# A change to a kernel

A Trainium2 kernel in raw Bass. Each change is traced through the code before it is run; then its result is given, and at the end why.

## The inputs

From the reference program:

~~~python
kernel_name = 'mk_recurrent_d1_jaxref_r4_ee35cf'
_drawn_inputs = setup_inputs
def setup_inputs(seed: int=0):
    np.random.seed(seed)
    _w = jnp.asarray
    def _L0_attn_setup():
        import jax, jax.numpy as jnp
        import numpy as np
        N_HEADS = 16
        ROPE_BASE = 10000.0
        def _rope(x):
            B, L, H, Dh = x.shape
            half = Dh // 2
            inv_freq = 1.0 / ROPE_BASE ** (jnp.arange(0, half, dtype=jnp.float32) / half)
            ang = jnp.arange(L, dtype=jnp.float32)[:, None] * inv_freq[None, :]
            cos = jnp.concatenate([jnp.cos(ang), jnp.cos(ang)], axis=-1).astype(x.dtype)
            sin = jnp.concatenate([jnp.sin(ang), jnp.sin(ang)], axis=-1).astype(x.dtype)
            cos = cos[None, :, None, :]
            sin = sin[None, :, None, :]
            x1, x2 = (x[..., :half], x[..., half:])
            rot = jnp.concatenate([-x2, x1], axis=-1)
            return x * cos + rot * sin
        key = jax.random.key(seed)
        k1, k2, k3 = jax.random.split(key, 3)
        B, L, D = (2, 512, 256)
        x = jax.random.normal(k1, (B, L, D), dtype=jnp.float32)
        w_qkv = jax.random.normal(k2, (3 * D, D), dtype=jnp.float32) * D ** (-0.5)
        w_out = jax.random.normal(k3, (D, D), dtype=jnp.float32) * D ** (-0.5)
        return {'x': x, 'w_qkv': w_qkv, 'w_out': w_out}
    _L0_attn_in = _L0_attn_setup()
    def _L0_ffn_setup():
        import jax, jax.numpy as jnp
        import numpy as np
        B, S, H, E, D = (4, 1024, 256, 8, 64)
        key = jax.random.key(seed)
        k0, k1, k2, k3, k4 = jax.random.split(key, 5)
        scale_h = 1.0 / np.sqrt(H)
        scale_d = 1.0 / np.sqrt(D)
        return {'x': jax.random.normal(k0, (B, S, H), dtype=jnp.float32), 'gate_w': jax.random.normal(k1, (E, H), dtype=jnp.float32) * scale_h, 'wg': jax.random.normal(k2, (E, H, D), dtype=jnp.float32) * scale_h, 'wu': jax.random.normal(k3, (E, H, D), dtype=jnp.float32) * scale_h, 'wd': jax.random.normal(k4, (E, D, H), dtype=jnp.float32) * scale_d}
    _L0_ffn_in = _L0_ffn_setup()
    _d = {'L0_attn_x': _L0_attn_in['x'], 'L0_attn_w_qkv': _L0_attn_in['w_qkv'], 'L0_attn_w_out': _L0_attn_in['w_out'], 'L0_ffn_gate_w': _L0_ffn_in['gate_w'], 'L0_ffn_wg': _L0_ffn_in['wg'], 'L0_ffn_wu': _L0_ffn_in['wu'], 'L0_ffn_wd': _L0_ffn_in['wd']}
    _x0 = _d['L0_attn_x']
    _d['L0_attn_x'] = jax.random.normal(jax.random.fold_in(jax.random.key(seed), 1), (2, 2048, 256), dtype=_x0.dtype)
    del _x0
    return _d
def setup_inputs(seed=0):
    import zlib
    import numpy as np
    out = dict(_drawn_inputs(seed))
    spreads = {}
    factors = {}
    for name, (base, spread) in spreads.items():
        noise = np.random.default_rng([zlib.crc32(name.encode()), seed]).standard_normal(out[name].shape)
        drawn = base * np.exp(spread * noise) if base else spread * noise
        out[name] = jnp.asarray(drawn.astype(out[name].dtype))
    for name, factor in factors.items():
        out[name] = (out[name] * factor).astype(out[name].dtype)
    return out
~~~

## The kernel

This version passes the check below. Parts that the changes do not touch are left out, as marked.

~~~python
import concourse.bass as bass
from concourse import mybir
from contextlib import ExitStack
def layer_kernel(nc, x_in, w_in, wout_in, wg_in, wu_in, wd_in, rope_in, ident_in, rank_in, out):
    F32, BF16, F32R = mybir.dt.float32, mybir.dt.bfloat16, mybir.dt.float32r
    ALU, ACT, AX = mybir.AluOpType, mybir.ActivationFunctionType, mybir.AxisListType
    B, L, D = 2, 2048, 256
    H, DH = 16, 16
    E, DE = 8, 64
    P = 128
    NT = B * L // P
    GT = 4
    NG = NT // GT
    W = GT * P
    KC = D // P
    KB = L // P
    XCUT = (0, GT, 2 * GT, 4 * GT, NT)
# ... lines 18 to 31 left out
    SC = 11
    FB = 3
# ... lines 34 to 38 left out
    NPART = 2
# ... lines 40 to 44 left out
    NH = B * H
# ... lines 46 to 48 left out
    NC = B * KC
    NR = 4
    CP = NH // 2 // NC
    LOADS = 6
    CUTS = 4
# ... lines 54 to 59 left out
    GROUPS = ((0, 1), (1, 2), (2, 4))
# ... lines 61 to 65 left out
    with ctx:
        def sb(name, shape, dt=F32):
            return ctx.enter_context(nc.sbuf_tensor(name, shape, dt))
        def sem(name):
            return ctx.enter_context(nc.semaphore(name))
# ... lines 71 to 93 left out
        def cut(shape, dt=F32):
            n = 1
            for s in shape:
                n *= s
            words = n * (2 if dt == BF16 else 4) // 4
            flat = arena[:, at[0]:at[0] + words]
            at[0] += words
            assert at[0] <= ARENA
            if dt == BF16:
                flat = flat.bitcast(BF16)
            if len(shape) == 1:
                return flat
            names = "abcd"[:len(shape)]
            return flat.rearrange(f"p ({' '.join(names)}) -> p {' '.join(names)}", **dict(zip(names, shape)))
# ... lines 108 to 118 left out
        onum = cut([NC, L])
        orec = cut([L])
        HEADS_AT = at[0]
        assert HEADS_AT >= GROUPS_END
# ... lines 123 to 130 left out
        assert at[0] <= HEADS_AT
        at[0] = HEADS_AT
        most = [cut([KB, len(GROUPS)]) for _ in range(2)]
        most_early = most[0].rearrange("p t c -> p (t c)")[:, 0:2 * KB].rearrange("p (t u) -> p t u", u=2)
        best_m = cut([KB])
        mpart = cut([NPART * KB])
        mrow = cut([NPART * KB])
        spread = [cut([L // P]) for _ in range(2)]
        wo_sb = cut([KC, D])
        res_at = at[0]
        down_up = [turn[:, i * 8:(i + 1) * 8, :].rearrange("p t w -> p (t w)") for i in range(2)]
        hr = [turn[:, 16 + 2 * i:18 + 2 * i, :].rearrange("p t w -> p (t w)") for i in range(2)]
        hu = [turn[:, 20 + 2 * i:22 + 2 * i, :].rearrange("p t w -> p (t w)") for i in range(2)]
        prob = [cut([L]) for _ in range(2)]
        prob += [x_sb[:, i * KB // 2:(i + 1) * KB // 2, :].rearrange("p t d -> p (t d)") for i in range(2)]
        pst = [prob[i].rearrange("p (m t) -> p m t", m=NM) for i in range(2)]
        after_prob, at[0] = at[0], res_at
        res = [cut([2, D]) for _ in range(NR)]
        assert at[0] <= after_prob
        at[0] = after_prob
        vst = [cut([KB, 32]) for _ in range(2)]
        osb = [cut([W]) for _ in range(2)]
        zeros_at = at[0]
        zeros = cut([ZR, D])
        after_zeros, at[0] = at[0], zeros_at
        hit = cut([NT, E])
        won = cut([NT, E])
        best_l = cut([NT])
        pos_f = cut([NT])
        expert_f = cut([NE])
        ends = [cut([2 * E]) for _ in range(2)]
        off = cut([E])
        assert at[0] <= after_zeros
        at[0] = after_zeros
        held = [cut([KB + NT, E]) for _ in range(2)]
        past_end = held[1].rearrange("p t e -> p (t e)")[:, 0:NE * (E - 1)].rearrange("p (i e) -> p i e", e=E - 1)
        own_b = cut([E], BF16)
        counts = cut([2 * E])
        tile_no = cut([NE])
        places = cut([FP])
# ... lines 171 to 176 stand in the diff
        x_loaded = [sem(f"x_loaded{i}") for i in range(len(XCUT) - 1)]
        ident_loaded = sem("ident_loaded")
        first_loaded = sem("first_loaded")
        weights_loaded = sem("weights_loaded")
        stats_done = sem("stats_done")
        dve_step = sem("dve_step")
        var_ready = sem("var_ready")
        std_ready = sem("std_ready")
        norm_ready = sem("norm_ready")
        xn_ready = sem("xn_ready")
        xt_done = sem("xt_done")
        xt_out = sem("xt_out")
        qkv_done = sem("qkv_done")
        qkv_out = sem("qkv_out")
        rotated = sem("rotated")
        rope_done = sem("rope_done")
        pt_done = sem("pt_done")
        hi_out = sem("hi_out")
        pt_out = sem("pt_out")
        parts_stored = [sem(f"parts_stored{i}") for i in range(2)]
        wo_loaded = sem("wo_loaded")
        rows_zeroed = sem("rows_zeroed")
        pool_step = sem("pool_step")
        route_step = sem("route_step")
        won_ready = sem("won_ready")
        off_ready = sem("off_ready")
        own_ready = sem("own_ready")
        counts_done = sem("counts_done")
        counts_out = sem("counts_out")
        expert_ready = sem("expert_ready")
        rows_sorted = sem("rows_sorted")
        expert_weights = sem("expert_weights")
        pads_zeroed = sem("pads_zeroed")
        xs_loaded = [sem(f"xs_loaded{i}") for i in range(XR)]
        xs_turned = sem("xs_turned")
        xs_out = sem("xs_out")
        hid_done = sem("hid_done")
        relu_done = sem("relu_done")
        hu_ready = sem("hu_ready")
        inter_ready = sem("inter_ready")
        inter_turned = sem("inter_turned")
        inter_out = sem("inter_out")
        down_staged = sem("down_staged")
        y_done = sem("y_done")
        y_out = sem("y_out")
        y_stored = [sem(f"y_stored{i}") for i in range(XR)]
        gate_ready = sem("gate_ready")
        first_ones = sem("first_ones")
        turn_ready = sem("turn_ready")
        table_set = sem("table_set")
        consts_ready = sem("consts_ready")
        a_loaded = [sem(f"a_loaded{i}") for i in range(2)]
        half_loaded = sem("half_loaded")
        e_scored = sem("e_scored")
        e_reduced = sem("e_reduced")
# ... lines 232 to 237 stand in the diff
        exp_done = [sem(f"exp_done{i}") for i in range(8)]
        pv_done = [sem(f"pv_done{i}") for i in range(2)]
        v_staged = [sem(f"v_staged{i}") for i in range(2)]
        o_out = [sem(f"o_out{i}") for i in range(2)]
        o_stored = [sem(f"o_stored{i}") for i in range(2)]
        spread_in = [sem(f"spread_in{i}") for i in range(2)]
        rec_ready = [sem(f"rec_ready{i}") for i in range(2)]
        rec_stored = [sem(f"rec_stored{i}") for i in range(2)]
        chunk_loaded = sem("chunk_loaded")
        chunk_weighed = sem("chunk_weighed")
        last_weighed = sem("last_weighed")
        last_stored = sem("last_stored")
        x_back = sem("x_back")
        sums_spread = sem("sums_spread")
        sum_rows_ready = sem("sum_rows_ready")
        proj_done = sem("proj_done")
        res_ready = [sem(f"res_ready{i}") for i in range(NR)]
        res_stored = [sem(f"res_stored{i}") for i in range(NR)]
        PSTORES = 16 * NPART * 2
        NW = 2
        NP = NH // 2
        BENDS = (25, 89)
        def banks_of_pair():
            oldest_first, banks = list(range(NBB)), []
            for n in range(2 * KB * QT):
                banks.append(oldest_first.pop(1 if n in BENDS else 0))
                oldest_first.append(banks[-1])
            return banks
        BANKS = banks_of_pair()
        assert BANKS[:NBB] == [BANKS[(n - NBB) % len(BANKS)] for n in range(NBB)]
        PAIR_BUSES = [BANKS.count(i) for i in range(NBB)]
        NB2 = KB // 2
        ENDT = KB // 2
        SETUP_STEPS = 7 * (len(XCUT) - 1)
        from_one = [*pv_done, *exp_done, *o_out, *o_stored, *a_reduced, *spread_in, *rec_stored]
        counters_set = sem("counters_set")
        def past(n):
            return n + 1
# ... lines 276 to 278 left out
        def last_head(pi, s):
            return isinstance(pi, int) and pi == NP - 1 and s == 1
# ... lines 281 to 284 left out
        def b_before(pi, s, kb, c):
            bank = b_bank(pi, s, kb, c)
            if last_head(pi, s):
                pairs, now = (NP - 1) * BANKS.count(bank), BANKS[:KB * QT] + LAST_BANKS[:kb * QT + c]
            else:
                pairs, now = pi * PAIR_BUSES[bank], BANKS[:place_in_pair(s, kb, c)]
            return pairs + now.count(bank)
        block = ctx.enter_context(nc.Block())
        def stack_loads(eng, head, qstack, kstack, base, done, cols=slice(0, L)):
            rows = bass.ds(head * DH, DH)
            for i, (q_part, k_part) in enumerate(((0, 0), (0, 1), (1, 0))):
                at = base + i * DH
# ... lines 297 to 299 left out
        def _(sp):
# ... lines 301 to 307 left out
            for p in range(NT // 2):
# ... lines 309 to 317 left out
                if p == NT // 8 - 1:
# ... lines 319 to 321 left out
                    for base in (ABASE, 0):
                        stack_loads(sp, 0, qs[0], ks[0], base, half_loaded, slice(0, L // 2))
# ... lines 324 to 332 left out
            def load_a(head, s):
                stack_loads(sp, head, qs[s], ks[s], ABASE, a_loaded[s])
            def load(head, s):
                stack_loads(sp, head, qs[s], ks[s], 0, loaded[s])
            def shift(head, s):
                sp.wait_ge(mrow_ready, head + 1)
                for q in range(4):
                    sp.dma_start(qs[s][KR:KS, :].rearrange("a (t q i) -> a t q i", q=4, i=32)[:, :, q, :],
                                 mrow[32 * q:32 * (q + 1), :]).then_inc(shift_loaded[s], 16)
                    if isinstance(head, int) and head == NH - 1:
                        sp.dma_start(qs[s][ABASE + KR:ABASE + KS, :].rearrange("a (t q i) -> a t q i", q=4, i=32)[:, :, q, :],
                                     mrow[32 * q:32 * (q + 1), :]).then_inc(shift_loaded[s], 16)
            def store_sums(head, s, pi):
                sp.wait_ge(o_out[s], past(pi + 1))
                sp.wait_ge(rec_stored[s], past(pi * 16))
                sp.dma_start(spread[s], osb[s][0:P:32, :]).then_inc(spread_in[s], 16)
                for c in range(QT):
                    sp.dma_start(onum_d[bass.ds(head * DH, DH), c * W:(c + 1) * W],
                                 osb[s][32 * c + 1:32 * c + 1 + DH, :]).then_inc(o_stored[s], 16)
            def store_inverse(head, s, pi):
                sp.wait_ge(rec_ready[s], pi + 1 + s)
                sp.dma_start(orec_d[bass.ds(head, 1), :].rearrange("h (c t) -> (h c) t", t=L // P),
                             spread[s]).then_inc(rec_stored[s], 16)
            def store_last():
                sp.wait_ge(last_weighed, 1)
                for c in range(QT):
                    sp.dma_start(onum[P - DH:P, NC - 1, c * W:(c + 1) * W],
                                 osb[1][32 * c + 1:32 * c + 1 + DH, :]).then_inc(last_stored, 16)
            def load_head(head, s):
                rows, m = slice(P - 2 * DH, P - DH), NC - 1
                sp.wait_ge(o_stored[s], past(16 * QT * NP))
                sp.dma_start(onum[rows, m, :], onum_d[head * DH:(head + 1) * DH, :]).then_inc(chunk_loaded, 16)
                sp.wait_ge(rec_stored[s], past(16 * NP))
                src = orec_d[head:head + 1, :].unsqueeze(1).to_broadcast([1, DH, L])
                sp.dma_start(orec[rows, :], src).then_inc(chunk_loaded, 16)
            def load_chunk(m, p0, p1):
                rows = slice(p0 * 2 * DH, p1 * 2 * DH)
                heads = slice((m * CP + p0) * 2, (m * CP + p1) * 2)
                if m:
                    sp.wait_ge(chunk_weighed, m)
                for s in range(2):
                    sp.wait_ge(o_stored[s], past(16 * QT * (m * CP + p1)))
                sp.dma_start(onum[rows, m, :], onum_d[m * P + rows.start:m * P + rows.stop, :]).then_inc(chunk_loaded, 16)
                for s in range(2):
                    sp.wait_ge(rec_stored[s], past(16 * (m * CP + p1)))
# ... lines 378 to 411 left out
            def pair(pi, between=None):
                for s in range(2):
                    n = pi * 2 + s
                    known = isinstance(n, int)
# ... lines 416 to 426 left out
                    if known and n == NH - 2:
                        for i in range(2):
                            sp.wait_ge(pv_done[i], past((NH - 1) * NB2))
# ... lines 430 to 436 left out
            for pi in range(FB - 1):
# ... lines 438 to 442 left out
            pair(FB - 1, experts)
            for m in range(NC):
                peeled = 2 * (m == NC - 1)
                with sp.Fori(max(m * CP, FB), (m + 1) * CP - peeled) as pi:
# ... lines 447 to 450 left out
                if not peeled:
                    load_chunk(m, 0, CP)
            pair(NP - 2)
            load_chunk(NC - 1, 0, CP - 1)
            pair(NP - 1)
# ... lines 456 to 459 left out
        def _(act):
# ... lines 461 to 504 left out
            for t in range(NT):
# ... lines 506 to 514 left out
                elif t + 2 * GT - 2 < NT:
# ... lines 516 to 525 left out
            def sums_out(s, pi):
                act.wait_ge(pv_done[1], past(pi * KB + (s + 1) * NB2))
                act.wait_ge(spread_in[s], past(pi * 16))
                act.wait_ge(o_stored[s], past(pi * (16 * QT)))
# ... lines 530 to 535 left out
            def experts():
# ... lines 537 to 539 left out
                sums_out(1, FB - 1)
# ... lines 541 to 557 left out
            def exps(pi, s, first):
                for kb in range(KB):
                    slots = 2 if last_head(pi, s) and kb >= 2 else len(prob)
                    if not (isinstance(pi, int) and pi * 2 * KB + s * KB + kb < slots):
                        act.wait_ge(pv_done[kb % 2], past(pi * KB + (s * NB2 + kb // 2 + 1 - slots // 2)))
                    for c in range(QT):
# ... lines 564 to 567 left out
                        if isinstance(pi, int) and pi == 0 and s == 0 and kb == 0 and c == 2:
                            act.wait_ge(counts_done, 1)
                            nc.scalar.copy(counts, ps[:, PVB, 0:2 * E]).then_inc(counts_out, 1)
                        if kb == 1 and c == (2 if last_head(pi, s) else 1) and not first:
# ... lines 572 to 574 left out
            for pi in range(1, FB):
# ... lines 576 to 578 left out
            exps(FB, 0, True)
            exps(FB, 1, False)
            with act.Fori(FB + 1, NP - 1) as pi:
                for s in range(2):
                    exps(pi, s, False)
            for s in range(2):
                exps(NP - 1, s, False)
            sums_out(1, NP - 1)
# ... lines 587 to 592 left out
        def _(dve):
            base, count = [0], [0]
            def link(ins, wait=True):
                count[0] += 1
                ins.then_inc(dve_step, 1)
                if wait:
                    dve.wait_ge(dve_step, base[0] + count[0])
# ... lines 600 to 602 left out
            def moments(k):
                ts = slice(XCUT[k], XCUT[k + 1])
                dve.wait_ge(stats_done, ts.stop)
                link(nc.vector.tensor_tensor(mean[:, ts], stats[:, ts, 1], stats[:, ts, 4], ALU.add))
                link(nc.vector.tensor_scalar(mean[:, ts], mean[:, ts], 0.5, None, ALU.mult))
                link(nc.vector.tensor_tensor(tmp[:, 0, ts], stats[:, ts, 1], stats[:, ts, 4], ALU.subtract))
                link(nc.vector.tensor_tensor(tmp[:, 0, ts], tmp[:, 0, ts], tmp[:, 0, ts], ALU.mult))
                link(nc.vector.tensor_tensor(tmp[:, 1, ts], stats[:, ts, 2], stats[:, ts, 5], ALU.add))
                link(nc.vector.tensor_scalar(tmp[:, 1, ts], tmp[:, 1, ts], 1.0 / D, EPS, ALU.mult, ALU.add))
                nc.vector.scalar_tensor_tensor(out=tmp[:, 2, ts], in0=tmp[:, 0, ts], scalar=0.25, in1=tmp[:, 1, ts],
                                               op0=ALU.mult, op1=ALU.add).then_inc(var_ready, 1)
# ... lines 614 to 621 left out
            for k in range(2):
# ... lines 623 to 626 left out
                if k == 0:
                    for j in range(GT):
                        ins = nc.vector.tensor_scalar(gate[:, j, :], x_sb[:, j, :], mean[:, j:j + 1], rstd[:, j:j + 1],
                                                      ALU.subtract, ALU.mult)
# ... lines 631 to 647 left out
            def low_part(t):
# ... lines 649 to 651 left out
                nc.vector.tensor_tensor(pst[p % 2][:, HM:NM, here].bitcast(F32R),
                                        ps[:, 5, :].rearrange("p (m t) -> p m t", m=HM),
                                        pst[p % 2][:, 0:HM, here], ALU.subtract).then_inc(pt_out, 1)
            def reduce_early(n, t, u):
                dve.wait_ge(e_scored, n + 1)
                nc.vector.tensor_reduce(most_early[:, t, u:u + 1], ps[:, 6:8, :], AX.XY, ALU.max).then_inc(e_reduced, 1)
# ... lines 658 to 663 left out
            for t in range(NT):
# ... lines 665 to 674 left out
                if t == 2 * GT - 1:
                    moments(3)
                    inverse(3)
                    assert count[0] == SETUP_STEPS
# ... lines 679 to 685 left out
            assert early[0] == NU
            nc.vector.memset(spread[1], 1.0)
            def reduce(t, head_slot, tile, u):
                lo, hi = GROUPS[u]
                dve.wait_ge(a_scored[u], t + (1 - KB))
                if hi - lo == 1:
                    nc.vector.tensor_reduce(most[head_slot][:, tile, u:u + 1], ps[:, AB + lo, :], AX.X,
                                            ALU.max).then_inc(a_reduced[u], 1)
                else:
                    nc.vector.tensor_reduce(most[head_slot][:, tile, u:u + 1], ps[:, AB + lo:AB + hi, :], AX.XY,
                                            ALU.max).then_inc(a_reduced[u], 1)
            def cut_maxima(k, head, head_slot, slot_before=None, uses=None):
                if k == 0:
                    if isinstance(head, int) and head == 0:
                        dve.wait_ge(e_reduced, NU)
                    else:
                        for u in range(len(GROUPS)):
                            dve.wait_ge(a_reduced[u], past(head * KB))
                    parts = most_early if isinstance(head, int) and head == 0 else most[head_slot]
                    link(nc.vector.tensor_reduce(best_m, parts, AX.X, ALU.max), wait=False)
                else:
                    dve.wait_ge(dve_step, base[0] + count[0])
                if k == 1:
                    link(nc.vector.tensor_copy(mpart[:, 0:KB].bitcast(F32R), best_m), wait=False)
                elif k == 2:
                    link(nc.vector.tensor_tensor(mpart[:, KB:2 * KB].bitcast(F32R), best_m, mpart[:, 0:KB], ALU.subtract),
                         wait=False)
                elif k == 3:
                    if uses is not None:
                        dve.wait_ge(shift_loaded[slot_before], uses)
                    nc.vector.transpose(mrow, mpart).then_inc(mrow_ready, 1)
# ... lines 717 to 721 left out
            def choose():
                full = [P, NT, E]
                dve.wait_ge(rows_zeroed, 16 * (NF // ZR))
                route(nc.vector.tensor_reduce(best_l, logits, AX.X, ALU.max))
                route(nc.vector.tensor_tensor(hit, logits, best_l.unsqueeze(2).to_broadcast(full), ALU.is_equal))
                route(nc.vector.tensor_tensor(hit, hit, rank[:].unsqueeze(1).to_broadcast(full), ALU.mult))
                route(nc.vector.tensor_reduce(best_l, hit, AX.X, ALU.max))
                nc.vector.tensor_tensor(won, hit, best_l.unsqueeze(2).to_broadcast(full), ALU.is_equal).then_inc(won_ready, 1)
            def experts_of_tiles(k):
# ... lines 731 to 733 left out
                    dve.wait_ge(off_ready, 1)
                    route(nc.vector.tensor_tensor(past_end, tile_no.unsqueeze(2).to_broadcast([P, NE, E - 1]),
                                                  end.unsqueeze(1).to_broadcast([P, NE, E - 1]), ALU.is_ge))
                elif k == 1:
                    route(nc.vector.tensor_reduce(expert_f, past_end, AX.X, ALU.add))
                elif k == 2:
                    route(nc.vector.tensor_tensor(by_8, by_8, places.unsqueeze(1).to_broadcast([P, NE // FP, FP]), ALU.mult))
                elif k == 3:
                    route(nc.vector.tensor_reduce(packed_f, by_8, AX.X, ALU.add))
                elif k == 4:
                    nc.vector.tensor_copy(expert, packed_f).then_inc(expert_ready, 1)
            base[0], count[0] = SETUP_STEPS, 0
            for k in range(CUTS):
                cut_maxima(k, 0, 0)
            for t in range(KB, AHEAD):
                for u in range(len(GROUPS)):
                    reduce(t, t // KB, t % KB, u)
                if t == KB:
                    choose()
            assert count[0] == CUTS - 1
            def invert(s, n):
                dve.wait_ge(spread_in[s], past(n * 16))
                nc.vector.reciprocal(spread[s], spread[s]).then_inc(rec_ready[s], 1)
            def step(pi, last_pair, s, kb):
                g = pi * (2 * KB) + (s * KB + kb)
                ahead = kb + AHEAD - KB
                coming = not (last_pair and s == 1)
                if kb == 1 and isinstance(pi, int) and pi < FB and pi + s:
                    experts_of_tiles(pi * 2 + s - 1)
                if kb == 5:
                    invert(1 - s, pi + s)
                for u in range(len(GROUPS)):
# ... lines 766 to 773 stand in the diff
                        step(pi, last_pair, s, kb)
            def experts():
                for j in range(NF2 + 1):
                    for i in (2 * j, 2 * j + 1):
                        if i >= NF:
                            continue
                        dve.wait_ge(relu_done, i + 1)
                        nc.vector.tensor_tensor(hu[i % 2], hr[i % 2], ps[:, EB + i % 2, DE:2 * DE], ALU.mult).then_inc(hu_ready, 1)
                        dve.wait_ge(hu_ready, i + 1)
                        if j >= 2:
                            dve.wait_ge(inter_turned, j - 1)
                        nc.vector.tensor_tensor(inter[j % 2][:, i % 2 * DE:(i % 2 + 1) * DE], hu[i % 2], hr[i % 2],
                                                ALU.mult).then_inc(inter_ready, 1)
                    if j >= 1:
                        dve.wait_ge(inter_turned, j)
                        if j >= 3:
                            dve.wait_ge(y_done, 2 * (j - 2))
                        nc.vector.tensor_copy(interT[(j - 1) % 2], ps[:, PVB, 0:P]).then_inc(inter_out, 1)
            for pi in range(FB):
                base[0], count[0] = pi * (2 * (CUTS - 1)) + (SETUP_STEPS + CUTS - 1), 0
# ... lines 794 to 805 stand in the diff
            dve.wait_ge(o_out[1], past(NP))
            nc.vector.tensor_tensor(osb[1], osb[1], prob[1][:, 0:W], ALU.mult).then_inc(last_weighed, 1)
            for b in range(B):
                for i in range(ENDT):
                    n = b * ENDT + i
                    if n == 0:
                        dve.wait_ge(gate_ready, 16 * NT)
                        dve.wait_ge(x_back, 16)
                    dve.wait_ge(proj_done, n + 1)
                    if n >= NR:
                        dve.wait_ge(res_stored[n % NR], 16 * (n // NR))
                    link(nc.vector.tensor_tensor(res[n % NR], ps[:, n % 4, :].rearrange("p (t d) -> p t d", d=D),
                                                 gate[:, 2 * n:2 * n + 2, :], ALU.mult))
                    nc.vector.tensor_tensor(res[n % NR], res[n % NR], x_sb[:, 2 * n:2 * n + 2, :],
                                            ALU.add).then_inc(res_ready[n % NR], 1)
        @block.gpsimd
        def _(pool):
            for counter in from_one:
                pool.sem_inc(counter, 1)
            pool.sem_inc(counters_set, 1)
            def step(ins):
                done[0] += 1
                ins.then_inc(pool_step, 1)
                pool.wait_ge(pool_step, done[0])
            done = [0]
            TT = nc.gpsimd.tensor_tensor
            nc.gpsimd.memset(zeros, 0.0).then_inc(pads_zeroed, 1)
            step(nc.gpsimd.memset(ones_b[:], 1.0))
            step(nc.gpsimd.affine_select(before_b[:], ones_b[:], [[1, P]], ALU.is_gt, 0.0, base=0, channel_multiplier=-1))
# ... lines 835 to 840 stand in the diff
                ins = nc.gpsimd.memset(vst[s], 1.0)
            ins.then_inc(consts_ready, 1)
            pool.wait_ge(consts_ready, 1)
            pool.wait_ge(weights_loaded, 16 * NW)
            hd = DH // 2
            for lo, src in ((0, 0), (hd, 0), (2 * hd, hd), (3 * hd, 2 * hd)):
                nc.gpsimd.tensor_copy(turn[:, :, lo:lo + hd], rope[:, :, src:src + hd]).then_inc(turn_ready, 1)
            pool.wait_ge(ident_loaded, 16)
            nc.gpsimd.tensor_copy(sum_rows[:].rearrange("p (c i) -> p c i", i=32),
                                  ident[:, 0:P:32].unsqueeze(2).to_broadcast([P, QT, 32])).then_inc(sum_rows_ready, 1)
            pool.wait_ge(turn_ready, 4)
            pool.wait_ge(sum_rows_ready, 1)
            for i in range(2):
                for lo in (32, ABASE + 32):
                    nc.gpsimd.memset(ks[i][lo:lo + 32, :], -1.0).then_inc(first_ones, 1)
            pool.wait_ge(first_ones, 4)
            def add_turned(t):
                pool.wait_ge(rotated, t + 1)
                if t >= 2:
                    pool.wait_ge(pt_done, t - 1)
                turned = rab[t % 2].rearrange("p (h w a d) -> p h w a d", w=2, a=2, d=DH // 2)
                out = rq[t % 2].rearrange("p (h a d) -> p h a d", a=2, d=DH // 2)
                for a in range(2):
                    TT(out[:, :, a, :], turned[:, :, 0, a, :], turned[:, :, 1, 1 - a, :], ALU.add).then_inc(rope_done, 1)
            for t in range(NT):
                add_turned(t)
            def route():
                pool.wait_ge(won_ready, 1)
                d, i = 1, 0
                while d < NT:
                    if d == 1:
                        step(nc.gpsimd.tensor_copy(held[1][:, KB:, :], won))
                        i = 1
                    a, b = held[i], held[1 - i]
                    step(TT(b[:, KB:, :], a[:, KB:, :], a[:, KB - d:KB - d + NT, :], ALU.add))
# ... lines 876 to 879 left out
            def assign():
# ... lines 881 to 883 left out
                step(nc.gpsimd.tensor_scalar(off, counts[:, E:2 * E], P / 2 - 0.5, 1.0 / P, ALU.add, ALU.mult))
                step(nc.gpsimd.tensor_scalar(off, off, 2.0 ** 23, None, ALU.add))
                step(nc.gpsimd.tensor_scalar(off, off, -2.0 ** 23, None, ALU.add))
                step(nc.gpsimd.tensor_copy(ends[0][:, E:], off))
                i, d = 0, 1
                while d < E:
                    step(TT(ends[1 - i][:, E:], ends[i][:, E:], ends[i][:, E - d:2 * E - d], ALU.add))
                    i, d = 1 - i, 2 * d
                step(TT(off, ends[i][:, E:], off, ALU.subtract))
                step(nc.gpsimd.tensor_scalar(off, off, float(P), -1.0, ALU.mult, ALU.add))
                TT(off, off, counts[:, 0:E], ALU.add).then_inc(off_ready, 1)
            def place(so_far):
# ... lines 896 to 898 left out
                step(TT(hit, so_far[:, KB:, :], off.unsqueeze(1).to_broadcast(full), ALU.add))
                step(TT(hit, hit, won, ALU.mult))
                for n in (4, 2):
                    step(TT(hit[:, :, 0:n], hit[:, :, 0:n], hit[:, :, n:2 * n], ALU.add))
                step(TT(pos_f.unsqueeze(2), hit[:, :, 0:1], hit[:, :, 1:2], ALU.add))
# ... lines 904 to 910 left out
                    nc.gpsimd.indirect_dma_start(xs_d, bass.IndirectOffsetOnAxis(ap=pos[:, t:t + 1], axis=0),
                                                 gate[:, t, :], None).then_inc(rows_sorted, 16)
            def collect(lo, hi):
                if lo == 0:
                    for i in range(XR):
                        pool.wait_ge(y_stored[i], 16 * len(range(i, NF // FG, XR)))
                    pool.wait_ge(rows_sorted, 16 * NT)
                for t in range(lo, hi):
                    if t:
                        pool.wait_ge(gate_ready, 16 * t)
                    nc.gpsimd.indirect_dma_start(gate[:, t, :], None, ys_d,
                                                 bass.IndirectOffsetOnAxis(ap=pos[:, t:t + 1], axis=0)).then_inc(gate_ready, 16)
            def stage(b, j, s, pi):
                pool.wait_ge(o_out[s], past(pi))
                h = j * 2 + s
                pool.wait_ge(consts_ready, 1)
                nc.gpsimd.tensor_copy(vst[s][:, :, 1:1 + DH],
                                      v_sb[:, b * KB:(b + 1) * KB, bass.ds(h * DH, DH)]).then_inc(v_staged[s], 1)
            def stage_down():
                pool.wait_ge(expert_ready, 1)
                pool.wait_ge(expert_weights, 16 * 8)
                pool.wait_ge(v_staged[1], FB + 1)
                for i in range(1, NF, 2):
                    g, z = divmod(i, FP)
                    if z == 1:
                        packed = pool.value_load(expert[0:1, g:g + 1], min_val=0, max_val=E ** FP - 1)
                    which = pool.snap(packed // E ** z % E, min_val=0, max_val=E - 1)
                    if i >= 4:
                        pool.wait_ge(y_done, i - 3)
                    if i > 1:
                        pool.wait_ge(down_staged, i // 2)
                    nc.gpsimd.tensor_copy(down_up[i // 2 % 2][DE:P, :].unsqueeze(1),
                                          wd2[DE:P, bass.ds(which, 1), :]).then_inc(down_staged, 1)
            def weigh(m):
                pool.wait_ge(chunk_loaded, 16 * 2 * (m + 1))
                nc.gpsimd.tensor_tensor(onum[:, m, :], onum[:, m, :], orec, ALU.mult).then_inc(chunk_weighed, 1)
            for s in range(2):
                stage(0, 0, s, 0)
            so_far = route()
            place(so_far)
            scatter(0, SC)
            stage(0, 1, 0, 1)
            scatter(SC, 2 * SC)
            stage(0, 1, 1, 1)
            scatter(2 * SC, NT)
            pool.wait_ge(v_staged[1], 2)
            pool.wait_ge(pt_done, NT)
            pool.wait_ge(pt_out, NT)
            for pi in range(2, FB):
                for s in range(2):
                    stage(0, pi, s, pi)
            for s in range(2):
                stage(0, FB, s, FB)
            stage_down()
            collect(0, SC)
            stage(0, FB + 1, 0, FB + 1)
            collect(SC, 2 * SC)
            stage(0, FB + 1, 1, FB + 1)
            collect(2 * SC, NT)
            for m in range(1, NC):
                b, first = divmod(m * CP, H // 2)
                skip = max(0, FB + 2 - m * CP)
                with pool.Fori(first + skip, first + CP) as j:
                    for s in range(2):
                        stage(b, j, s, j + b * (H // 2))
                weigh(m - 1)
            pool.wait_ge(chunk_loaded, 16 * 2 * (NC + 1))
            nc.gpsimd.tensor_tensor(onum[0:P - DH, NC - 1, :], onum[0:P - DH, NC - 1, :], orec[0:P - DH, :],
                                    ALU.mult).then_inc(chunk_weighed, 1)
        @block.tensor
        def _(pe):
            pe.wait_ge(counters_set, 1)
            pe.wait_ge(ident_loaded, 16)
            for _ in range(WARM):
                nc.tensor.matmul(ps[:, 7, 0:P], ident[:], ident[:], start=True, stop=True)
            pe.wait_ge(first_loaded, 16)
            def turn_x(n, i):
                pe.wait_ge(xn_ready, n + 1)
                if n or i:
                    pe.wait_ge(xt_out, n * 2 + i)
                for j in range(2 * i, 2 * i + 2):
                    for k in range(KC):
                        last = nc.tensor.transpose(ps[:, 4, (2 * k + j % 2) * P:(2 * k + j % 2 + 1) * P],
                                                   gate[:, n * GT + j, k * P:(k + 1) * P], ident[:])
                last.then_inc(xt_done, 1)
            def qkv(t, k):
                n, j = divmod(t, GT)
                o = 2 * (t % 2)
                if j % 2 == 0 and k == 0:
                    pe.wait_ge(xt_out, n * 2 + 1 + j // 2)
                if t >= 2 and k == 0:
                    pe.wait_ge(qkv_out, t - 1)
                xt = xnT[n % 2][:, k, j * P:(j + 1) * P]
                nc.tensor.matmul(ps[:, o, :], xt, w_sb[:, k, 0:QK], start=(k == 0), stop=(k == KC - 1))
                last = nc.tensor.matmul(ps[:, o + 1, 0:VG], xt, w_sb[:, k, QK:QK + VG],
                                        start=(k == 0), stop=(k == KC - 1))
                if k == KC - 1:
                    last.then_inc(qkv_done, 1)
            def turn_q(t):
                pe.wait_ge(rope_done, 2 * (t + 1))
                if t:
# ... lines 1012 to 1015 left out
            def score_early(n, t, u):
# ... lines 1017 to 1023 left out
                for h, base in enumerate((ABASE, 0)):
                    last = nc.tensor.matmul(ps[:, 6 + h, :], qs[0][base:base + KR, t * P:(t + 1) * P].bitcast(F32R),
                                            ks[0][base:base + KR, (2 * u + h) * W:(2 * u + h + 1) * W].bitcast(F32R),
# ... lines 1027 to 1059 left out
            def score_a(t, head_slot, tile, c):
                u = GROUP_OF[c]
                if c == GROUPS[u][0]:
                    pe.wait_ge(a_reduced[u], past(t - KB))
                ins = nc.tensor.matmul(ps[:, AB + c, :], qs[head_slot][ABASE:ABASE + KR, tile * P:(tile + 1) * P].bitcast(F32R),
                                       ks[head_slot][ABASE:ABASE + KR, c * W:(c + 1) * W].bitcast(F32R), start=True, stop=True)
                if c == GROUPS[u][1] - 1:
                    ins.then_inc(a_scored[u], 1)
            def score(pi, s, kb, c):
                bank = b_bank(pi, s, kb, c)
                pe.wait_ge(exp_done[bank], past(b_before(pi, s, kb, c)))
                if last_head(pi, s) and kb * QT + c < QT:
                    pe.wait_ge(a_reduced[GROUP_OF[c]], past(NH * KB - KB))
# ... lines 1073 to 1075 left out
            def weigh_values(n, lo, hi):
                pi, in_pair = divmod(n, 2 * KB)
                s, kb = divmod(in_pair, KB)
                if kb == 0 and lo == 0:
                    pe.wait_ge(v_staged[s], pi + 1)
                    pe.wait_ge(o_out[1 - s], past(pi + s))
                if lo == 0:
                    for c in range(1, QT):
                        pe.wait_ge(exp_done[b_bank(pi, s, kb, c)], past(b_before(pi, s, kb, c) + 1))
# ... lines 1085 to 1090 left out
            def weigh_behind(p, first):
                place, step = p % ROUND, first + (p - first * QT) // ROUND * 2 - 2
                if p < first * QT + ROUND:
# ... lines 1094 to 1096 left out
                elif place == 3:
                    weigh_values(step + 1, 0, W // 2)
                elif place == 5:
# ... lines 1100 to 1104 left out
            for t in range(KB, AHEAD):
                if t == AHEAD - 1:
                    pe.wait_ge(loaded[0], 16 * LOADS)
                    pe.wait_ge(shift_loaded[0], 64)
# ... lines 1109 to 1122 left out
            def pair(pi, last_pair, hold=False):
                for s in range(2):
                    for kb in range(KB):
# ... lines 1126 to 1128 left out
                        with_a = (not last_pair or (s == 0 and ahead < KB)) and not (pi == FB and s == 0 and kb == 0)
# ... lines 1130 to 1134 left out
                        if with_b and kb == KB - 1:
                            pe.wait_ge(loaded[b_slot], (pi + 1 + s) * (16 * LOADS))
                            pe.wait_ge(shift_loaded[b_slot], (pi + 1 + s) * 64 + 64 * last_head(b_pi, b_slot))
                        first = FB * 2 * KB if pi >= FB else 0
# ... lines 1139 to 1144 left out
                        for c in range(QT):
# ... lines 1146 to 1154 left out
                            elif held_back:
                                if c == 0:
                                    weigh_values(g - 1, 0, W)
                                elif c == QT - 1:
                                    open_experts()
                                    weigh_values(g, 0, W)
                            else:
                                weigh_behind((g + 1) * QT + c, first)
# ... lines 1163 to 1177 left out
            def open_experts():
                for c in range(QT):
                    pe.wait_ge(exp_done[b_bank(FB - 1, 1, KB - 1, c)], past(b_before(FB - 1, 1, KB - 1, c) + 1))
                turn_sorted(0)
            def open_heads():
                pe.wait_ge(loaded[0], (FB + 1) * (16 * LOADS))
                pe.wait_ge(shift_loaded[0], (FB + 1) * 64)
                pe.wait_ge(xs_out, NF)
                pe.wait_ge(hu_ready, NF)
                for c in range(2):
                    score(FB, 0, 0, c + 1)
                    score_a(FB * (2 * KB) + AHEAD, 1, AHEAD - KB, c)
            def experts():
                pe.wait_ge(a_reduced[GROUP_OF[TBS[1] - AB]], past(FB * 2 * KB + AHEAD - KB))
                turn_sorted(1)
                pe.wait_ge(expert_weights, 16 * 8)
                for j in range(NF2 + 2):
# ... lines 1195 to 1208 left out
                    if 1 <= j <= NF2:
                        if j == 1:
                            pe.wait_ge(o_out[1], past(FB))
# ... lines 1212 to 1217 left out
                    if j >= 2:
                        if j == 2:
                            pe.wait_ge(a_reduced[GROUP_OF[YB - AB]], past(FB * 2 * KB + AHEAD - KB))
                        elif j <= NF2:
# ... lines 1222 to 1235 left out
                score(FB, 0, 0, 0)
                for c in range(2, QT):
                    score_a(FB * (2 * KB) + AHEAD, 1, AHEAD - KB, c)
                spin(3, PVB)
            for pi in range(FB):
                pair(pi, False, hold=(pi == FB - 1))
            experts()
            score(FB, 0, 0, QT - 1)
            for pi in range(FB, NP - 1):
                pair(pi, False)
            pair(NP - 1, True)
            for b in range(B):
                for i in range(ENDT):
# ... lines 1249 to 1255 left out
                    if n == 1:
                        pe.wait_ge(o_out[1], past(NP))
                        pe.wait_ge(sum_rows_ready, 1)
                        pe.wait_ge(exp_done[AB], past(LAST_BANKS.count(AB)))
                        nc.tensor.matmul(ps[:, AB, :], sum_rows[:], osb[1], start=True, stop=True).then_inc(sums_spread, 1)
                    if n == PVB:
                        pe.wait_ge(o_out[1], past(NP))
# ... lines 1263 to 1303 left out
~~~

## The check

Each version is built for the chip and then run in the instruction-level simulator with its race detector on. The run must end, and the outputs must be finite and agree with the reference within bounds. A version can fail by a data race, a semaphore race, a deadlock, NaN or inf, wrong values, a read of memory that it has not written, or a refusal by the build. The simulator fills memory that was never written with NaN and refuses most reads of bytes that still belong to an earlier tile.

## Change 1, to the kernel above

~~~diff
--- before.py
+++ after.py
@@ -171,6 +171,7 @@
         pos = cut([NT]).bitcast(mybir.dt.int32)
         expert = cut([NE // FP]).bitcast(mybir.dt.int32)
         packed_f = cut([NE // FP])
+        nothing = cut([KB])
         ps = ctx.enter_context(nc.psum_tensor("ps", [P, 8, 512], F32))
         def bank_b(i):
             return ps[:, i, :].bitcast(BF16)
@@ -232,6 +233,9 @@
         a_scored = [sem(f"a_scored{i}") for i in range(len(GROUPS))]
         a_reduced = [sem(f"a_reduced{i}") for i in range(len(GROUPS))]
         mrow_ready = sem("mrow_ready")
+        best_ready = sem("best_ready")
+        high_ready = sem("high_ready")
+        low_ready = sem("low_ready")
         shift_loaded = [sem(f"shift_loaded{i}") for i in range(2)]
         loaded = [sem(f"loaded{i}") for i in range(2)]
         scored = [sem(f"scored{i}") for i in range(8)]
@@ -766,8 +770,18 @@
                     if not last_pair or (s == 0 and ahead < KB):
                         reduce(g + AHEAD, (s + 1 + ahead // KB) % 2, ahead % KB, u)
                     k = 2 * (ahead - KB) + u // 2
-                    if u != 1 and 0 <= k < CUTS and coming:
-                        cut_maxima(k, pi * 2 + (s + 1), 1 - s, s, (pi + 1) * 64)
+                    if u != 1 and coming:
+                        if isinstance(pi, int) and pi < FB:
+                            if 0 <= k < CUTS:
+                                cut_maxima(k, pi * 2 + (s + 1), 1 - s, s, (pi + 1) * 64)
+                        elif k == 0:
+                            for v in range(len(GROUPS)):
+                                dve.wait_ge(a_reduced[v], past((pi * 2 + (s + 1)) * KB))
+                            nc.vector.tensor_reduce(best_m, most[1 - s], AX.X, ALU.max).then_inc(best_ready, 1)
+                        elif k == 2:
+                            dve.wait_ge(low_ready, pi * 2 + (s + 1 - 2 * FB))
+                            dve.wait_ge(shift_loaded[s], (pi + 1) * 64)
+                            nc.vector.transpose(mrow, mpart).then_inc(mrow_ready, 1)
             def pair(pi, last_pair):
                 for s in range(2):
                     for kb in range(KB):
@@ -794,12 +808,11 @@
                 pair(pi, False)
                 assert count[0] == 2 * (CUTS - 1)
             experts()
+            base[0], count[0] = FB * (2 * (CUTS - 1)) + (SETUP_STEPS + CUTS - 1), 0
             with dve.Fori(FB, NP - 1) as pi:
-                base[0], count[0] = pi * (2 * (CUTS - 1)) + (SETUP_STEPS + CUTS - 1), 0
                 pair(pi, False)
-                assert count[0] == 2 * (CUTS - 1)
-            base[0], count[0] = (NP - 1) * (2 * (CUTS - 1)) + (SETUP_STEPS + CUTS - 1), 0
             pair(NP - 1, True)
+            assert count[0] == 0
             base[0], count[0] = base[0] + count[0], 0
             dve.wait_ge(sums_spread, 1)
             link(nc.vector.reciprocal(prob[1][:, 0:W], ps[:, AB, :]))
@@ -835,6 +848,7 @@
             nc.gpsimd.iota(tile_no, [[1, NE]], base=0, channel_multiplier=0, allow_small_or_imprecise_dtypes=True)
             for z in range(FP):
                 nc.gpsimd.memset(places[:, z:z + 1], float(E ** z))
+            nc.gpsimd.memset(nothing, 0.0)
             for i in range(2):
                 nc.gpsimd.memset(held[i][:, 0:KB, :], 0.0)
             for s in range(2):
~~~

### Trace

1. The diff, hunk by hunk.
   - Allocation: `nothing = cut([KB])` adds 16 fp32 words per partition to the arena, after `packed_f`.
   - Semaphores: `best_ready`, `high_ready` and `low_ready` are created.
   - Vector `step`: for integer `pi < FB` the old `cut_maxima` chain stays. Otherwise step `k == 0` reduces `most[1 - s]` into `best_m` and increments `best_ready`. Step `k == 2` waits on `low_ready` and `shift_loaded[s]`, then transposes `mpart` into `mrow` and increments `mrow_ready`.
   - Vector loop: `base`/`count` are set once before `Fori(FB, NP - 1)`, and an `assert count[0] == 0` follows the last pair.
   - GpSimd setup: `nc.gpsimd.memset(nothing, 0.0)` is added.

2. Allocation. `nothing` takes 16 × 4 = 64 bytes per partition. `cut` carries `assert at[0] <= ARENA`. The value of `ARENA` and many of the cuts are in left-out lines, so the total cannot be formed. The growth is small, and nothing printed shows it overrunning. The tile starts at the current `at[0]`, past `packed_f`, so among the printed cuts it overlaps none.

3. GpSimd memset. It writes SBUF fp32, which GpSimd may do, and no PSUM is touched. Its neighbours are the `places` memsets and the `held` memsets, which write other bytes. No printed line reads `nothing`. It has no increment of its own, but with no reader and no other writer of its bytes there is nothing to order.

4. The removed work in the Vector `step`. In the old chain, for every coming head:
   - `k == 0` reduced into `best_m`;
   - `k == 1` copied `best_m` to `mpart[:, 0:KB]` with float32r rounding;
   - `k == 2` subtracted to make `mpart[:, KB:2 * KB]`;
   - `k == 3` waited for the previous shift loads and transposed.

   For `pi >= FB` the two `mpart` writes go, along with their `dve_step` waits. Question: which instruction now writes `mpart`? The names suggest a split on another engine: `best_ready` handed over, `high_ready` between the two halves, `low_ready` handed back. Each name has to be followed to its users.

5. Users of the new names. `best_ready` occurs in its creation and in the reduce's `.then_inc(best_ready, 1)`. `high_ready` occurs in its creation only. `low_ready` occurs in its creation and in `dve.wait_ge(low_ready, pi * 2 + (s + 1 - 2 * FB))`. The left-out lines are untouched by the diff and belong equally to the version before, where these Python names did not exist, so no left-out line can increment them. A check of the hunk headers: the offsets run +1, then +4 after the semaphores, +14 after `step`, and +13 after the loop hunk. The last hunk's `-835`/`+848` agrees with 13, as it should with no hunk missing between them. After that hunk the diff has no further text, so the GpSimd functions `stage`, `weigh` and `collect` and the loop `pool.Fori(first + skip, first + CP)` are as before.

6. Could `low_ready` begin above zero? The prologue raises `for counter in from_one: pool.sem_inc(counter, 1)`. The list `from_one` holds `pv_done`, `exp_done`, `o_out`, `o_stored`, `a_reduced`, `spread_in` and `rec_stored`. `low_ready` is not in it. Its value is therefore 0 throughout the run.

7. Is the wait reached? H = 16 and B = 2 give NH = 32, NP = 16, and FB = 3. For `pi` 0, 1 and 2 the calls are `pair(pi, False)` with an integer below FB, so the old branch runs. Its count is three linked steps for each of two heads, matching `assert count[0] == 2 * (CUTS - 1)` = 6. That assertion, held by the passing code, also shows that k takes the values 0, 1 and 2 in each `s`; the value of `AHEAD` is in a left-out line but is not needed.

8. First trip of the loop, `pi` = 3 as a register value. `isinstance(pi, int)` is false, so the new branch is emitted. `coming` is `not (last_pair and s == 1)`, which is true. At s = 0, k = 0, the reduce waits on `a_reduced[v]` for `past(7 * 16)`, which covers the tiles of head 7 that `reduce` has just finished. It then writes `best_m`. The earlier readers of `best_m` were the `k == 1` and `k == 2` steps of `pi` = 2, and the `k == 3` wait on `dve_step` came after both, so this write is ordered.

9. Same trip, `k == 2`. This arises with `ahead - KB` = 1 and `u` = 0, since `u` = 1 is excluded. The wait is for `low_ready` ≥ 3 × 2 + (0 + 1 − 6) = 1. The value is 0 and nothing increments it. The Vector queue stops here. The Trainium skill's PSUM page describes the Vector queue as strict FIFO, so no later Vector work passes the stopped wait.

10. What follows. `mrow_ready` does not rise for head 7, so the sync engine's `shift` stays in `sp.wait_ge(mrow_ready, head + 1)`. Later `a_reduced` increments also come from Vector, and TensorE's `score_a` waits on them. The GpSimd loop and the final stores then starve. Middle trips (for example `pi` = 8, threshold 11 at s = 0) and the last pair (`pi` = 15, threshold 25 at s = 0) would need increments that do not exist either, but they are not reached.

11. The counter hunk. With no `link` in the new branch, `dve_step` stays at FB × 6 + SETUP_STEPS + 3 after the FB pairs. `base` is set to that value and `count` stays 0, so the assert holds while the kernel is built, and the later `link` after `sums_spread` would wait for the right number.

12. Weighing. The fault met first is certain on every schedule: at `pi` = 3 Vector waits for `low_ready` ≥ 1 and no instruction increments it. Stale `mpart` values would be the next fault, since nobody rewrites `mpart`, but the transpose that would read them lies behind the wait. An arena overrun at build is possible only if less than 64 bytes per partition are free, and no printed line supports that. The forecast is a hang.

Verdict before the run: it deadlocks (chance of passing: 2 in 100).

### Result

The version deadlocked.

~~~text
DeadlockException: Deadlock detected!
simulate(): machine quiescent with 37 timeline(s) still parked — deadlock:
  core 0 I-11208: parked on SemWait { wait: SyncWait { sync_type: semaphore, id: 168, ant_name: Some("a_reduced1"), wait_mode: sem_ge_imm, wait_value: Some(115), wait_reg: None }, receive_overhead_ns: 29 }
  core 0 I-21021: parked on SemWait { wait: SyncWait { sync_type: semaphore, id: 173, ant_name: Some("low_ready"), wait_mode: sem_ge_reg, wait_value: None, wait_reg: Some("DVE_tmp_5300") }, receive_overhead_ns: 11 }
  core 0 I-2861: parked on SemWait { wait: SyncWait { sync_type: semaphore, id: 178, ant_name: Some("scored0"), wait_mode: sem_ge_imm, wait_value: Some(148), wait_reg: None }, receive_overhead_ns: 8 }
[cut]
~~~

## Trying a fix

Steps 5 and 9 found it: the message parks an instruction on `low_ready`, which no line increments. The `a_reduced1` wait at 115 is the starvation of step 10. A repair must supply both `mpart` halves between `best_ready` and `low_ready`; GpSimd already clears `nothing`.

~~~diff
--- before.py
+++ after.py
@@ -956,4 +956,10 @@
                     nc.gpsimd.tensor_copy(down_up[i // 2 % 2][DE:P, :].unsqueeze(1),
                                           wd2[DE:P, bass.ds(which, 1), :]).then_inc(down_staged, 1)
+            def split_best(i):
+                pool.wait_ge(best_ready, i)
+                pool.wait_ge(mrow_ready, i + 2 * FB)
+                TT(mpart[:, 0:KB].bitcast(F32R), best_m, nothing, ALU.add).then_inc(high_ready, 1)
+                pool.wait_ge(high_ready, i)
+                TT(mpart[:, KB:2 * KB].bitcast(F32R), best_m, mpart[:, 0:KB], ALU.subtract).then_inc(low_ready, 1)
             def weigh(m):
                 pool.wait_ge(chunk_loaded, 16 * 2 * (m + 1))
@@ -978,6 +984,8 @@
             stage_down()
             collect(0, SC)
+            split_best(1)
             stage(0, FB + 1, 0, FB + 1)
             collect(SC, 2 * SC)
+            split_best(2)
             stage(0, FB + 1, 1, FB + 1)
             collect(2 * SC, NT)
@@ -987,6 +995,8 @@
                 with pool.Fori(first + skip, first + CP) as j:
                     for s in range(2):
+                        split_best(j * 2 + (b * H + s - 2 * FB - 1))
                         stage(b, j, s, j + b * (H // 2))
                 weigh(m - 1)
+            split_best(2 * (NP - FB) - 1)
             pool.wait_ge(chunk_loaded, 16 * 2 * (NC + 1))
             nc.gpsimd.tensor_tensor(onum[0:P - DH, NC - 1, :], onum[0:P - DH, NC - 1, :], orec[0:P - DH, :],
~~~

GpSimd makes 25 splits, numbered 1 to 25, matching Vector's thresholds. Each precedes the staging that needs the next head's progress, and the last follows `weigh(2)`, so no circular wait is seen. `mrow_ready` guards `mpart`, and `low_ready` guards `best_m`. The risks are the float32r rounding of a GpSimd add, and an order resting on left-out sync lines or `AHEAD`. They leave a pass likely. Chance of passing: 77 in 100.

The patched version passed the check.

The pass confirms 25 float32r splits on GpSimd and their order with the staging. It does not test the `mrow_ready` wait alone, and the patched version was not run on a chip. The patch cures the fault and keeps the hand-over to GpSimd. It gives up some freedom in GpSimd's queue: `collect` and `stage` calls behind a split wait for Vector's `best_ready`. No other printed place needs mending.

## Why change 1 failed

The rule is in the code: a wait for at least a count never passes when the count lies above the highest value its semaphore can reach. Before the change these lines were safe because Vector wrote both halves of `mpart` itself and counted its own steps in `dve_step`. The Trainium skill's hang guide lists unsatisfiable semaphore waits as a cause of kernel hangs, so a chip would hang too (not run).

The trace in hindsight. The forecast was right. Steps 5, 6 and 9 decided it, and they hold: no increment of `low_ready`, no preset, and a first threshold of 1. The thresholds 11 and 25 of step 10 recount correctly. Step 10's starvation of `shift` and GpSimd rests partly on left-out lines, and none of the three parked waits that the message prints belongs to either of them. Reaching the simulator settles the arena doubt of steps 2 and 12. The second fault, stale `mpart`, is absent from the patched version, where both halves are rewritten before each `low_ready` increment.

To carry over. When a change moves a stage of a chain to another engine through new semaphores, list for each new name its creation, increments and waits, and compare its starting value plus its increments with the first and last threshold.
